# A change to a kernel

A Trainium2 kernel in raw Bass. Each change is traced through the code before it is run; then its result is given, and at the end why.

## The inputs

The reference program's inputs, by name, type and shape:

~~~text
x: float32 [2, 256, 96, 96]
L0_conv_w_a: float32 [9, 256, 3, 3]
L0_conv_w_b: float32 [9, 256, 3, 3]
L0_conv_w_c: float32 [9, 256, 3, 3]
L0_conv_w_d: float32 [9, 256, 3, 3]
L0_conv_w_proj: float32 [256, 1280, 1, 1]
L0_conv_b_proj: float32 [256]
L0_conv_gn_gamma: float32 [256]
L0_conv_gn_beta: float32 [256]
L0_ffn_router_w: float32 [8, 256]
L0_ffn_w1: float32 [8, 256, 256]
L0_ffn_b1: float32 [8, 256]
L0_ffn_w2: float32 [8, 256, 256]
L0_ffn_b2: float32 [8, 256]
~~~

## The kernel

This version passes the check below. Parts that the changes do not touch are left out, as marked.

~~~python
from contextlib import ExitStack
import numpy as np
import concourse.bass as bass
from concourse import mybir
ALU = mybir.AluOpType
ACT = mybir.ActivationFunctionType
AX = mybir.AxisListType
F32 = mybir.dt.float32
F32R = mybir.dt.float32r
F16 = mybir.dt.float16
I32 = mybir.dt.int32
ds = bass.ds
IMAGES, C, H, W = 2, 256, 96, 96
CC = C // 128
PIX = H * W
# ... lines 16 to 19 left out
RT = 48
# ... lines 21 to 24 left out
R = 4
T = R * W
# ... lines 27 to 34 left out
CLASSES = 16
UNITS1 = 16
STEPS = UNITS1 + 3 * CLASSES
# ... lines 38 to 41 left out
E = 8
TC = 384
TT = TC // 128
TP = 2 * TT
CPAIRS = PIX // (2 * TC)
# ... lines 47 to 49 left out
HELD = 3
# ... lines 51 to 55 left out
S = 256
CAP = PIX + S
ETILES = PIX * TOP // S + E
STREAM = IMAGES * ETILES
XC = C + 4
MARK = C
# ... lines 62 to 72 stand in the diff
    return (np.asarray(values)[None, :] == np.arange(n)[:, None]).astype(np.float16)
def pixel_codes():
    y, x = np.divmod(np.arange(PIX), W)
# ... lines 76 to 108 left out
KIN = (112, 120, 108, 128)
# ... lines 110 to 137 left out
def build(nc, a):
    with ExitStack() as ctx:
        def sbuf(on, name, shape, dt=F32):
            return on.enter_context(nc.sbuf_tensor(name, shape, dt))
        def psum(on, name, shape, dt=F32):
            return on.enter_context(nc.psum_tensor(name, shape, dt))
        def sem(name):
            return ctx.enter_context(nc.semaphore(name))
        def sems(names):
            return [sem(n) for n in names.split()]
# ... lines 148 to 150 left out
        xs_dram = nc.dram_tensor("expert_in", [XROWS, XC], F32).ap()
        ys_dram = nc.dram_tensor("expert_out", [TOP * TOKENS + IMAGES * 2 * E * S, C], F32).ap()
        w_dram = nc.dram_tensor("expert_weights", [2, 128, E, 2, CC * C], F32).ap()
# ... lines 154 to 166 left out
        before = sbuf(ctx, "before", [128, 2, 128], F16)
# ... lines 168 to 190 left out
        with ExitStack() as r1:
            r_res = sbuf(r1, "r_res", [128, TP, C])
# ... lines 193 to 195 left out
            r_rstd = sbuf(r1, "r_rstd", [128, 2, TP])
            r_more = sbuf(r1, "r_more", [128, 2, TP])
            r_nmr = sbuf(r1, "r_nmr", [128, 2, TP])
# ... lines 199 to 209 left out
        with ExitStack() as r1:
# ... lines 211 to 217 left out
            with ExitStack() as r2:
                ones = sbuf(r2, "ones", [128, 128])
            rows_st = sbuf(r1, "rows_st", [W, 2, R, 2, C], F16)
            xc_hi = sbuf(r1, "xc_hi", [128, 2, CC, T], F32R)
            xc_lo = sbuf(r1, "xc_lo", [128, 2, CC, T], F32R)
            g_rows = sbuf(r1, "g_rows", [W, 2, R, 3, NB, 3 * TAPS])
            stats = sbuf(r1, "stats", [128, 2, 4, 6])
            mv = sbuf(r1, "mv", [128, 2, 4, 2])
            std = sbuf(r1, "std", [128, 2, 4])
# ... lines 227 to 235 stand in the diff
            bias_parts0 = sbuf(r1, "bias_parts0", [128, 2, ETILES, E])
        r_ln = sbuf(ctx, "r_ln", [128, HELD, TP, XC])
# ... lines 238 to 241 left out
        conv = ExitStack()
        patches = sbuf(conv, "patches", [128, RING, 8 * 2 * C], F16)
        bands = sbuf(conv, "bands", [128, 2, 2, 2 * HALF], F16)
        cat_hi = sbuf(conv, "cat_hi", [128, 2, CC, 2 * HALF], F32R)
        cat_lo = sbuf(conv, "cat_lo", [128, 2, CC, 2 * HALF], F32R)
# ... lines 247 to 252 stand in the diff
        filt_t = sbuf(conv, "filt_t", [KF, PIX], F16)
        sel = sbuf(conv, "sel", [KF, NB, 9, 128], F16)
        conv.close()
        w1_now = sbuf(ctx, "w1_now", [128, 2, 2, CC, C], F32R)
        e_x = sbuf(ctx, "e_x", [128, EX, S // 128, XC])
        w1 = sbuf(ctx, "w1", [128, E, 2, CC * C], F32R)
        sbuf(ctx, "to_y_acc", [128, 416], mybir.dt.uint8)
        e_act = sbuf(ctx, "e_act", [128, 2, CC, S])
# ... lines 261 to 277 left out
        w2 = sbuf(ctx, "w2", [128, E, 2, CC * C], F32R)
# ... lines 279 to 305 left out
        ident_in, bias_in, first_in, consts_in, phase_left, phase_entered = sems(
            "ident_in bias_in first_in consts_in phase_left phase_entered")
        w_loaded, wp_loaded, w_hi_done, w_lo_done, pads_zeroed = sems(
            "w_loaded wp_loaded w_hi_done w_lo_done pads_zeroed")
        x_loaded = sems("x_loaded0 x_loaded1")
        rows_stored = sems("rows_stored0 rows_stored1")
        tok_ready, mv_done, std_done, rstd_done, nmr_done = sems(
            "tok_ready mv_done std_done rstd_done nmr_done")
        xn_done, rows_hi_done, rows_done, ch_ready, xc_hi_done, xc_done = sems(
            "xn_done rows_hi_done rows_done ch_ready xc_hi_done xc_done")
        product_ready, product_kept, taps_centre, taps_near, taps_added = sems(
            "product_ready product_kept taps_centre taps_near taps_added")
        c_consts_in, shift_loaded = sems("c_consts_in shift_loaded")
        f_taken, f_max, f_dve, f_sub, f_exp, f_hi_done, f_split, ft_copied = sems(
            "f_taken f_max f_dve f_sub f_exp f_hi_done f_split ft_copied")
        band_ready, band_hi_done, band_done = sems("band_ready band_hi_done band_done")
        out_ready, cat_hi_done, cat_done, proj_done, y_added = sems(
            "out_ready cat_hi_done cat_done proj_done y_added")
        y_stored = sem("y_stored")
        patch_loaded = sems("patch_loaded0 patch_loaded1 patch_loaded2")
        patch_pooled = sems("patch_pooled0 patch_pooled1 patch_pooled2")
        gn_dve, gn_act, gn_pe = sems("gn_dve gn_act gn_pe")
        r_loaded = sems("r_loaded0 r_loaded1 r_loaded2")
        r_stored = sems("r_stored0 r_stored1")
        r_relu, r_x1, r_tok, r_kept, r_stat, r_moment, r_dev, r_rst, r_factor, r_lnd, r_resd = sems(
            "r_relu r_x1 r_tok r_kept r_stat r_moment r_dev r_rst r_factor r_lnd r_resd")
        r_read, r_picked, r_eith, r_ranked, r_based, r_spread, r_placed = sems(
# ... lines 333 to 339 stand in the diff
        e_loaded = sems("e_loaded0 e_loaded1 e_loaded2")
        e_turned, e_hi_done, e_lo_done, e_used, w_ready, w_hi_ready, e_first, e_act_done = sems(
            "e_turned e_hi_done e_lo_done e_used w_ready w_hi_ready e_first e_act_done")
        h_hi_done, h_lo_done, e_second, e_out_done = sems("h_hi_done h_lo_done e_second e_out_done")
        e_scattered = sems("e_scattered0 e_scattered1 e_scattered2 e_scattered3")
        o_loaded = sems("o_loaded0 o_loaded1 o_loaded2 o_loaded3")
        res_loaded = sem("res_loaded")
        o_first, o_summed, o_turned, o_copied = sems("o_first o_summed o_turned o_copied")
        o_stored = sems("o_stored0 o_stored1")
# ... lines 349 to 364 left out
        def after(eng, signal, count):
            if count > 0:
                eng.wait_ge(signal, count)
# ... lines 368 to 407 left out
        def kind(s):
            return 0 if s < UNITS1 else 1 + (s - UNITS1) % 3
        def strip(s):
            return s // 2, s % 2
        def grid(s):
            return (s - UNITS1) // 3 // 4, (s - UNITS1) // 3 % 4
        def parts(s):
            return 3 if kind(s) == 3 else 2
        def unit(s):
            if s <= UNITS1:
                return 4 * s
            n, b = divmod(s - UNITS1, 3)
            return 4 * UNITS1 + 14 * n + 4 * b
# ... lines 421 to 432 stand in the diff
            def __init__(self, ticks, relu_from, add_from):
                self.ticks = ticks[:SLOTS]
                turn = lambda first, late: {self.ticks[2 * b + first] + late: b for b in range(BLOCKS) if 2 * b + first >= 0}
                self.relu, self.add = turn(*relu_from), turn(*add_from)
                self.slot = {u: k for k, u in enumerate(self.ticks)}
                self.pair_end = {self.ticks[TP * p + TP - 1]: p for p in range(CPAIRS)}
                self.pair_rank = {self.ticks[TP * p + RANK_AT]: p for p in range(CPAIRS)}
# ... lines 440 to 443 left out
        plans = (Schedule(conv_ticks, (-2, 2), (-1, 1)), Schedule(expert_ticks, (-3, 1), (-3, 3)))
        def ranked_in(k):
            return (k - RANK_AT) // TP if k >= RANK_AT and (k - RANK_AT) % TP == 0 else None
        def slots_before(r, k):
            return r * SLOTS_KEPT + sum(i < ITILES or ranked_in(i) is not None for i in range(k))
        SLOTS_KEPT = sum(i < ITILES or ranked_in(i) is not None for i in range(SLOTS))
# ... lines 450 to 456 stand in the diff
            return 16 * sum(1 if early(k) else 2 for k in range(g % OB, g + 1, OB))
# ... lines 458 to 462 left out
        def halves(s):
            return (384, 192) if kind(s) == 3 else (HALF, HALF)
# ... lines 465 to 497 left out
        def free_first_patches(eng, m):
# ... lines 499 to 503 left out
            eng.wait_ge(pads_zeroed, 16 * 4 * IMAGES)
# ... lines 505 to 529 left out
        def _(sp):
            sp.dma_start(ident[:], a["k_ident"]).then_inc(ident_in, 16)
            for k in range(2):
                sp.dma_start(x_in[:, k], x_dram[0, :, :, k * T:(k + 1) * T]).then_inc(x_loaded[k], 16)
# ... lines 534 to 537 left out
                     (before[:], a["k_before"]), (region[:], a["k_region"]), (token[:], a["k_token"]),
                     (etiles[:], a["k_etiles"]), (b1[:], a["b1"]))
# ... lines 540 to 545 stand in the diff
                    sp.dma_start(dst, rows_st[:, k % 2].rearrange("p r z c -> p r (z c)")).then_inc(rows_stored[k % 2], 16)
                for k in range(GROUPS):
                    if k >= 2:
                        sp.wait_ge(tok_ready, m * GROUPS + k - 1)
                    if m or k >= 2:
                        sp.dma_start(x_in[:, k % 2], x_dram[m, :, :, k * T:(k + 1) * T]).then_inc(x_loaded[k % 2], 16)
                    if k == 2:
                        sp.dma_start(shift[:], a["k_shift"]).then_inc(shift_loaded, 16)
                    if m == 0 and 3 <= k < 3 + len(later):
                        dst, src = later[k - 3]
# ... lines 556 to 561 stand in the diff
                for n in range(loads(0)):
                    if not second_queue(0, n):
# ... lines 564 to 566 left out
                sp.wait_ge(pads_zeroed, 16 * 4 * IMAGES)
                leave(sp)
                enter(sp, m * (2 * N_ENG) + 2 * N_ENG)
                def load_patches(s):
                    if s >= RING:
                        sp.wait_ge(out_ready, m * UNITS + unit(s - RING + 1))
# ... lines 573 to 575 left out
                def store_rows_of(ry, n):
                    o, i = divmod(n, 3)
                    if n % 3 == 0:
                        sp.wait_ge(y_added, 4 * (m * Y_UNITS + UNITS1 + 4 * ry + 4))
# ... lines 580 to 582 left out
                def store_residual(g):
                    sp.wait_ge(r_resd, TT * (g + 1))
                    half = g % 2 * TT
# ... lines 586 to 602 stand in the diff
                        store_residual(kept)
# ... lines 604 to 624 stand in the diff
                kept += 1
            for n in range((STEPS - UNITS1 - 18 + 1) // 2, 18):
                store_rows_of(n // 6, n % 6)
            def fill_ends(r):
                sp.wait_ge(tabled, r * TABLE_ALL + TABLE_ENDS)
                for e in range(E):
                    first = r * XBLOCK + e * CAP
                    end = sp.value_load(region_end[0:1, r, e:e + 1], min_val=first, max_val=first + PIX)
                    sp.dma_start(xs_dram[ds(end, S)], a["k_fill"][r, e]).then_inc(filled, 16)
                sp.wait_ge(filled, 16 * E * (IMAGES + r + 1))
                for u in range(HELD):
                    sp.wait_ge(r_scattered[u], 16 * TP * TOP * (CPAIRS // HELD) * (r + 1))
                sp.wait_ge(tabled, (r + 1) * TABLE_ALL)
            def load_tile(n):
# ... lines 639 to 643 left out
                sp.dma_start(e_x[:, n % EX].rearrange("p j c -> p (j c)"),
                             xs_dram[ds(row, S)].rearrange("(p j) c -> p (j c)", p=128)).then_inc(e_loaded[n % EX], 16)
            def load_outputs(g):
                n = g % OB
                if g == GROUPS_OUT:
                    for u in range(EO):
                        sp.wait_ge(e_scattered[u], 16 * (S // 128) * STREAM // EO)
# ... lines 651 to 656 left out
            sp.wait_ge(out_ready, UNITS + unit(62))
# ... lines 658 to 660 left out
            for n in range(EX, STREAM):
# ... lines 662 to 665 left out
                if n == STREAM - 2 * EARLY:
                    for u in range(2):
                        sp.wait_ge(r_stored[u], 16 * ALL_PAIRS)
# ... lines 669 to 979 left out
        def _(act):
# ... lines 981 to 1010 left out
            def keep_slot(r, k):
                p = r * CPAIRS + k // TP
                if k < ITILES:
# ... lines 1014 to 1016 left out
                    if k % TP == 0 and p >= HELD:
                        act.wait_ge(r_scattered[p % HELD], 16 * TP * TOP * (p // HELD))
# ... lines 1019 to 1033 left out
            def residual(p, i):
                if i == 0:
                    act.wait_ge(r_factor, p + 1)
                if i % TT == 0:
                    after(act, r_stored[i // TT], 16 * p)
                act.activation(r_res[:, i], r_ln[:, p % HELD, i, 0:C], ACT.Identity,
                               bias=r_nmr[:, p % 2, i:i + 1], scale=r_more[:, p % 2, i:i + 1]).then_inc(r_resd, 1)
            def norm_tile(p, i):
                act.activation(r_ln[:, p % HELD, i, 0:C], r_ln[:, p % HELD, i, 0:C], ACT.Identity,
                               bias=r_nmr[:, p % 2, i:i + 1], scale=r_rstd[:, p % 2, i:i + 1]).then_inc(r_lnd, 1)
            def routing(r, u):
                plan = plans[r]
# ... lines 1046 to 1048 left out
                k = plan.slot.get(u - 1)
                if k is not None:
                    keep_slot(r, k)
                b = plan.relu.get(u)
                if b is not None:
                    relu_block(r * BLOCKS + b)
                p = plan.pair_end.get(u - 4)
                if p is not None:
# ... lines 1057 to 1066 stand in the diff
                N = m * GROUPS
                if m:
# ... lines 1069 to 1080 left out
                def keep_products(k, r):
                    after(act, taps_added, N + k - 1)
                    n = unit_at["tap", m, k, r]
                    act.wait_ge(product_ready, n + 1)
                    act.activation(g_rows[:, k % 2, r].rearrange("p i b k -> p (i b k)"),
                                   ps_a[0:W, n % BANKS, 0:GCOL], ACT.Copy).then_inc(product_kept, 1)
# ... lines 1087 to 1092 stand in the diff
                    n = unit_at["own", m, k, o]
                    act.wait_ge(product_ready, n + 1)
                    act.activation(y_acc[:, o, k * T:(k + 1) * T], ps_a[:, n % BANKS, 0:T], ACT.Identity,
# ... lines 1096 to 1099 left out
                def keep_filters(b, h):
                    n = unit_at["turned", m, b, h]
                    act.wait_ge(product_ready, n + 1)
# ... lines 1103 to 1112 stand in the diff
                        deviation(k + 1)
                    if k:
                        keep_own(k - 1, 0)
                        if turned is not None:
# ... lines 1117 to 1156 left out
                def band_hi(s, j):
                    k, first, n = KIN[kind(s)], j * halves(s)[0], halves(s)[j]
                    act.wait_ge(band_ready, 2 * (m * STEPS + s) + j + 1)
                    act.activation(bands[0:k, s % 2, 0, first:first + n], ps_b[0:k, 0:n], ACT.Relu).then_inc(band_hi_done, 1)
                def cat(s, c, j):
                    n = unit(s) + c * parts(s) + j
# ... lines 1163 to 1172 stand in the diff
                        load_block(j)
                    act.wait_ge(gn_dve, 9)
                band_hi(0, 0)
                band_hi(0, 1)
                for s in range(STEPS):
                    if s + 1 < STEPS:
                        band_hi(s + 1, 0)
                    for n in range(CC * parts(s)):
                        cat(s, n // parts(s), n % parts(s))
                        if n == 1 and s + 1 < STEPS:
                            band_hi(s + 1, 1)
                        if m and s == 0 and n == 3:
                            relu_block(0)
                        if m and s == 1 and n == 3:
# ... lines 1187 to 1199 stand in the diff
                act.activation(e_hi[:, n % 2], ps_x[:, n % 2], ACT.Copy).then_inc(e_hi_done, 1)
            def hidden(n):
                u = n % 2
                r, i = divmod(n, ETILES)
# ... lines 1204 to 1208 left out
                act.activation(h_hi[:, u], e_act[:, u], ACT.Copy).then_inc(h_hi_done, 1)
            def weights_hi(n):
# ... lines 1211 to 1214 left out
                act.activation(w1_now[:, u:u + 1, 0].rearrange("p u c f -> p u (c f)"), w1[:, ds(e, 1), 0], ACT.Copy).then_inc(w_hi_ready, 1)
# ... lines 1216 to 1218 left out
            def write_out(g):
# ... lines 1220 to 1224 left out
                act.activation(o_out[:, u], ps_t[:, bank, :, 0:TC], ACT.Copy).then_inc(o_copied, 1)
                act.wait_ge(o_copied, g + 1)
                act.dma_start(out_dram[r, :, :, i * TC:(i + 1) * TC], o_out[:, u]).then_inc(o_stored[u], 16)
            def load_outputs(g):
                n = g % OB
                if g == 0:
                    act.wait_ge(tabled, IMAGES * TABLE_ALL)
                    for u in range(2):
                        act.wait_ge(r_stored[u], 16 * ALL_PAIRS)
                    for u in range(HELD):
                        act.wait_ge(r_scattered[u], 16 * TP * TOP * (ALL_PAIRS // HELD))
                    for u in range(EO):
                        act.wait_ge(e_scattered[u], 16 * (S // 128) * ETILES // EO)
                after(act, o_summed, g - OB + 1)
                act.dma_start(o_y[:, n].rearrange("p k z c -> p k (z c)"),
                              ys_dram[g * 2 * TC:(g + 1) * 2 * TC].rearrange("(k p z) c -> p k (z c)", k=TT, p=128)
                              ).then_inc(o_loaded[n], 16)
                act.dma_start(o_acc[:, n].rearrange("p k c -> p (k c)"), res_dram[g]).then_inc(o_loaded[n], 16)
# ... lines 1243 to 1249 stand in the diff
            act.wait_ge(y_pooled, 16 * 6)
            for j in range(RY):
# ... lines 1252 to 1255 left out
            for n in range(STREAM):
# ... lines 1257 to 1272 left out
                if n + 2 == ETILES:
                    act.wait_ge(tabled, IMAGES * TABLE_ALL)
# ... lines 1275 to 1293 left out
        def _(dve):
# ... lines 1295 to 1300 left out
            def weights_lo(n):
# ... lines 1302 to 1304 left out
                dve.tensor_tensor(flat(w[:, 1]), stage, flat(w[:, 0]).bitcast(F32), ALU.subtract).then_inc(w_lo_done, 1)
# ... lines 1306 to 1352 left out
            def choose(r, i, part):
# ... lines 1354 to 1356 left out
                if part == 0:
                    raw = r_raw[:, p % 2].rearrange("p (t e) -> p t e", e=E)
                    dve.wait_ge(r_factor, p + 1)
                    dve.tensor_tensor(r_pick[:, 0], raw, every(r_rstd[:, p % 2]), ALU.mult).then_inc(r_read, 1)
# ... lines 1361 to 1377 left out
                elif part == 4:
# ... lines 1379 to 1381 left out
                    dve.tensor_tensor(r_either[:, 0:TP], chosen[:, 0], chosen[:, 1], ALU.add).then_inc(r_eith, 1)
# ... lines 1383 to 1388 left out
            def place(r, i, part):
# ... lines 1390 to 1392 left out
                if part == 0:
                    dve.wait_ge(r_kept, slots_before(r, TP * i + RANK_AT + 1))
                    after(dve, started, r)
                    dve.tensor_tensor(r_slot[:], counts[:, 0:TP], next_slot[:].rearrange("p (o e) -> p o e", o=1)
                                      .broadcast_to([128, TP, E]), ALU.add).then_inc(r_spread, 1)
                    dve.wait_ge(r_spread, 3 * p + 1)
                    dve.tensor_tensor(next_slot[:], next_slot[:], counts[:, TP], ALU.add).then_inc(r_based, 1)
                elif part == 1:
                    dve.tensor_copy(marks[:, :, MARK], r_mark[:, p % 2])
                    dve.tensor_copy(marks[:, :, MARK + 1], token[:, p * TP:(p + 1) * TP])
                    dve.tensor_tensor(r_slot_of[:].rearrange("p a t e -> p a (t e)"),
                                      r_chosen[:, p % 2].rearrange("p a t e -> p a (t e)"),
                                      r_slot[:].rearrange("p (a t) e -> p a (t e)", a=1).broadcast_to([128, TOP, TP * E]),
                                      ALU.mult).then_inc(r_spread, 1)
                else:
                    dve.wait_ge(r_spread, 3 * p + 2)
                    dve.tensor_reduce(r_pos_f[:].rearrange("p a t -> p (a t)"),
# ... lines 1410 to 1415 stand in the diff
                done[0] += 1
                dve.wait_ge(tabled, done[0])
            def tables(r, part):
# ... lines 1419 to 1421 left out
                if part == 0:
                    dve.wait_ge(r_based, (r + 1) * CPAIRS)
                    if r == 0:
                        dve.wait_ge(r_scattered[0], 16 * TP * TOP * (CPAIRS // HELD))
# ... lines 1426 to 1460 left out
            def first_biases(r):
                one, each = (bias_parts0[:, 0], tables1.ge[:])[r], (bias_parts0[:, 1], bias_parts1[:])[r]
                if r == 0:
                    dve.wait_ge(r_scattered[1], 16 * TP * TOP * (CPAIRS // HELD))
# ... lines 1465 to 1470 left out
            def routing(r, u):
                plan = plans[r]
# ... lines 1473 to 1475 left out
                k = plan.slot.get(u - 2)
                if k is not None and k < ITILES:
                    moments(r, k)
                p = plan.pair_end.get(u - 5)
                if p is not None:
                    deviations(r * CPAIRS + p)
                for part in range(6):
# ... lines 1483 to 1488 stand in the diff
                        place(r, p, part)
                for part in range(5):
                    if plan.pair_rank.get(u - 4 - 2 * part) == CPAIRS - 1:
                        tables(r, part)
            for m in range(IMAGES):
# ... lines 1494 to 1510 left out
                def factors(k):
# ... lines 1512 to 1514 left out
                    dve.scalar_tensor_tensor(out=nmr[0:W, k % 2], in0=mv[0:W, k % 2, :, 0], scalar=-1.0, in1=rstd[0:W, k % 2],
                                             op0=ALU.mult, op1=ALU.mult).then_inc(nmr_done, 1)
                nine = lambda z: z.rearrange("p (g k) -> p g k", k=TAPS)
                rows = lambda z: z.rearrange("p (r b k) -> p r b k", r=R2, b=NB)
                def lower(b):
# ... lines 1520 to 1522 left out
                    dve.tensor_tensor(rows(f_low[:, u]), rows(ps_a[0:W, n % BANKS, 0:R2 * FCOL]), taps[:, row:row + R2, :, 1, :],
                                      ALU.add).then_inc(f_taken, 1)
# ... lines 1525 to 1527 left out
                    dve.tensor_tensor(nine(f_low[:, u]), nine(f_low[:, u]), fred[:, 2 * u].unsqueeze(2).broadcast_to([W, R2 * NB, TAPS]),
                                      ALU.subtract).then_inc(f_sub, 1)
                def weights(b):
# ... lines 1531 to 1533 left out
                    dve.tensor_reduce(fred[:, 1], nine(f_low[:, b % 2]), AX.X, ALU.add).then_inc(f_dve, 1)
# ... lines 1535 to 1537 left out
                    dve.scalar_tensor_tensor(out=nine(f_low[:, b % 2]), in0=nine(f_low[:, b % 2]), scalar=SCALE,
                                             in1=fred[:, 3].unsqueeze(2).broadcast_to([W, R2 * NB, TAPS]),
                                             op0=ALU.mult, op1=ALU.mult).then_inc(f_dve, 1)
                    dve.wait_ge(f_dve, base + 3)
                    if b:
                        dve.wait_ge(product_ready, unit_at["turned", m, b - 1, 1] + 1)
                    filters = f_low[:, b % 2].rearrange("p (r f) -> p r f", r=R2)
# ... lines 1545 to 1550 stand in the diff
                        statistics(k + 1)
                    dve.wait_ge(xc_hi_done, N + k + 1)
                    dve.tensor_tensor(xc_lo[:, u], ps_ch[:, :, 0:T], xc_hi[:, u].bitcast(F32),
                                      ALU.subtract).then_inc(xc_done, 1)
# ... lines 1555 to 1557 left out
                    after(dve, rows_stored[u], 16 * (m * (GROUPS // 2) + k // 2))
                    dve.tensor_scalar(rows_st[:, u, :, 0], xn[:, u], SCALE, None, ALU.mult).then_inc(rows_hi_done, 1)
                    if summed_in(k) is not None:
                        lower(summed_in(k))
                    if weighed_in(k) is not None:
                        weights(weighed_in(k))
# ... lines 1564 to 1569 stand in the diff
                    weights_lo(0)
                    weights_lo(1)
# ... lines 1572 to 1582 left out
                def band_lo(s, j):
                    k, first, n = KIN[kind(s)], j * halves(s)[0], halves(s)[j]
                    dve.wait_ge(band_hi_done, 2 * (m * STEPS + s) + j + 1)
                    dve.scalar_tensor_tensor(out=bands[0:k, s % 2, 1, first:first + n], in0=ps_b[0:k, 0:n], scalar=0.0,
                                             in1=bands[0:k, s % 2, 0, first:first + n],
                                             op0=ALU.max, op1=ALU.subtract).then_inc(band_done, 1)
                def split(s, c, j):
                    n = unit(s) + c * parts(s) + j
                    dve.wait_ge(cat_hi_done, m * UNITS + n + 1)
                    dve.scalar_tensor_tensor(out=cat_pixels(cat_lo[:, s % 2, c], s, j), in0=out_pixels(ps_o[:, n % 2], s),
                                             scalar=UNSCALE, in1=cat_pixels(cat_hi[:, s % 2, c].bitcast(F32), s, j),
                                             op0=ALU.mult, op1=ALU.subtract).then_inc(cat_done, 1)
                def add(s, o, half):
                    if s == UNITS1 + 2 and o == 0 and half == 0:
                        dve.wait_ge(y_added, 4 * (m * Y_UNITS + UNITS1))
                    dve.wait_ge(proj_done, 4 * (m * STEPS + s) + 2 * o + half + 1)
                    here = grid_pixels(y_acc[:, o], s, half)
                    dve.tensor_tensor(here, chunk_pixels(ps_y[:, o, half, 0:HALF], s), here, ALU.add).then_inc(y_added, 1)
                def seen(ry, n):
                    o, i = n // 6, n % 6
                    if n == 0:
                        dve.wait_ge(y_added, 4 * (m * Y_UNITS + UNITS1 + 4 * ry + 4))
# ... lines 1605 to 1607 left out
                def adds(s, o):
# ... lines 1609 to 1618 stand in the diff
                band_lo(0, 0)
                band_lo(0, 1)
                for s in range(STEPS):
                    if s + 1 < STEPS:
                        band_lo(s + 1, 0)
                    for n in range(CC * parts(s)):
                        split(s, n // parts(s), n % parts(s))
                        if n == 1 and s + 1 < STEPS:
                            band_lo(s + 1, 1)
                        if m and s == 1 and n == 0:
                            add_block(0)
                        if m:
# ... lines 1631 to 1639 stand in the diff
                            seen(ry, 2 * late + n)
                for o in range(CC):
                    adds(STEPS - 1, o)
# ... lines 1643 to 1646 left out
            dve.memset(r_ln[:, 0, :, MARK:XC], 0.0)
            dve.drain()
            def input_lo(n):
# ... lines 1650 to 1652 left out
                dve.tensor_tensor(e_lo[:, u], ps_x[:, u], e_hi[:, u].bitcast(F32), ALU.subtract).then_inc(e_lo_done, 1)
                if r:
                    dve.wait_ge(e_scattered[n % EO], 16 * (S // 128) * ((n - ETILES) // EO + 1))
                dve.scalar_tensor_tensor(out=e_dest[:, i], in0=e_x[:, x, :, MARK], scalar=erank[r][:, i:i + 1],
                                         in1=e_x[:, x, :, MARK + 1], op0=ALU.is_gt, op1=ALU.add).then_inc(e_used, 1)
            def weights(n):
# ... lines 1659 to 1662 left out
                dve.tensor_copy(w1_now[:, u:u + 1, 1].rearrange("p u c f -> p u (c f)"), w1[:, ds(e, 1), 1]).then_inc(w_ready, 1)
            def hidden_lo(n):
                u = n % 2
                dve.wait_ge(h_hi_done, n + 1)
                dve.tensor_tensor(h_lo[:, u], e_act[:, u], h_hi[:, u].bitcast(F32), ALU.subtract).then_inc(h_lo_done, 1)
            def output(n):
# ... lines 1669 to 1675 left out
                dve.tensor_tensor(e_out[:, n % EO], ps_2[:, u], b2[:, ds(e, 1)].broadcast_to([128, S // 128, C]),
                                  ALU.add).then_inc(e_out_done, 1)
# ... lines 1678 to 1682 left out
            def gates(r):
# ... lines 1684 to 1693 left out
                dve.tensor_tensor(gate[:, 1, here], soft1[:, 5], soft1[:, 2], ALU.mult).then_inc(gate_done, 1)
            def weigh_first(g):
# ... lines 1696 to 1701 left out
                for k in range(TT):
                    t = g * TT + k
                    rest = res_early[:, g - GROUPS_OUT, k] if early(g) else o_acc[:, n, k]
                    dve.scalar_tensor_tensor(out=o_acc[:, n, k], in0=o_y[:, n, k, 0], scalar=gate[:, 0, t:t + 1],
                                             in1=rest, op0=ALU.mult, op1=ALU.add).then_inc(o_first, 1)
            def weigh_second(g):
                n = g % OB
                after(dve, o_turned, g - 1)
                for k in range(TT):
                    t = g * TT + k
                    dve.wait_ge(o_first, t + 1)
# ... lines 1713 to 1719 stand in the diff
            input_lo(1)
            first_biases(0)
            dve.memset(r_ln[:, 1, :, MARK:XC], 0.0)
# ... lines 1723 to 1753 left out
        def _(pool):
# ... lines 1755 to 1761 left out
            def scatter_rows(p, q):
                if q == 0:
                    pool.wait_ge(r_placed, p + 1)
                    pool.wait_ge(r_lnd, TP * (p + 1))
                for k in range(4 * q, 4 * q + 4):
                    t, z = divmod(k, TOP)
                    pool.indirect_dma_start(out=xs_dram, out_offset=bass.IndirectOffsetOnAxis(ap=r_pos[:, p % HELD, z, t:t + 1], axis=0),
                                            in_=r_ln[:, p % HELD, t], in_offset=None).then_inc(r_scattered[p % HELD], 16)
            for m in range(IMAGES):
# ... lines 1771 to 1775 left out
                for k in range(GROUPS):
                    n, u = m * GROUPS + k, k % 2
                    def add(i, b, nb):
                        row, end = k * R + PAD - (i - 1) * (DILS[b] if i != 1 else 0), 0
                        while end < R:
                            at_row, first = (row + end) % RT, end
# ... lines 1782 to 1879 left out
~~~

## The check

Each version is built for the chip and then run in the instruction-level simulator with its race detector on. The run must end, and the outputs must be finite and agree with the reference within bounds. A version can fail by a data race, a semaphore race, a deadlock, NaN or inf, wrong values, a read of memory that it has not written, or a refusal by the build. The simulator fills memory that was never written with NaN and refuses most reads of bytes that still belong to an earlier tile.

## Change 1, to the kernel above

~~~diff
--- before.py
+++ after.py
@@ -62,11 +62,13 @@
 XBLOCK = E * CAP + E * S
 XROWS = IMAGES * XBLOCK
 EARLY = 5
+EARLY_W = 3
 BIG = 1e30
 OB = 4
 EX = 3
 EO = 4
 GROUPS_OUT = PIX // TC
+WS_LEN = 8 * CC * C
 def at(start, n, step=1):
     return slice(start, start + (n - 1) * step + 1, step)
 def one_hot(values, n):
@@ -227,9 +229,6 @@
             rstd = sbuf(r1, "rstd", [128, 2, 4])
             nmr = sbuf(r1, "nmr", [128, 2, 4])
         with ExitStack() as r1:
-            ws_in = sbuf(r1, "ws_in", [128, 2, 2, CC * C])
-            ws_out = sbuf(r1, "ws_out", [128, 2, 2, 2, CC * C], F32R)
-        with ExitStack() as r1:
             tables0 = Tables(r1, "tables0")
         with ExitStack() as r1:
             sbuf(r1, "first_held", [128, TP, XC])
@@ -247,6 +246,11 @@
         with ExitStack() as r1:
             wg_stage = sbuf(r1, "wg_stage", [128, CC * GCOL])
             wp_stage = sbuf(r1, "wp_stage", [128, 5 * CC * C])
+        with ExitStack() as r1:
+            sbuf(r1, "first_own", [128, PIX - WS_LEN], F32)
+            ws_in = sbuf(r1, "ws_in", [128, 4, WS_LEN // 4])
+            sbuf(r1, "second_own", [128, PIX - WS_LEN], F32)
+            ws_out = sbuf(r1, "ws_out", [128, 2, 2, 2, CC * C], F32R)
         y_acc = sbuf(conv, "y_acc", [128, CC, PIX])
         ident16 = sbuf(conv, "ident16", [W, W], F16)
         wp = sbuf(conv, "wp", [128, 2, 4 * CC, C], F32R)
@@ -333,7 +337,9 @@
             "r_read r_picked r_eith r_ranked r_based r_spread r_placed")
         rs_ready, rs_done = sems("rs_ready rs_done")
         r_scattered = sems("r_scattered0 r_scattered1 r_scattered2")
-        ws_loaded, ws_hi, ws_lo, ws_stored = sems("ws_loaded ws_hi ws_lo ws_stored")
+        ws_hi, ws_lo = sems("ws_hi ws_lo")
+        ws_loaded = sems("ws_loaded0 ws_loaded1 ws_loaded2 ws_loaded3")
+        ws_stored = sems("ws_stored0 ws_stored1")
         y_pooled, filled, tabled, started = sems("y_pooled filled tabled started")
         w_loaded_1, w_loaded_2, b2_loaded = sems("w_loaded_1 w_loaded_2 b2_loaded")
         b1_steps, gate_exp, gate_steps, gate_done = sems("b1_steps gate_exp gate_steps gate_done")
@@ -421,12 +427,7 @@
         UNITS = unit(STEPS)
         RANK_AT = TP + 4
         SLOTS = RANK_AT + TP * (CPAIRS - 1) + 1
-        conv_ticks = list(range(unit(2) + 1, unit(UNITS1), 3))
-        for s_ in range(UNITS1, STEPS):
-            first = 2 if kind(s_) == 1 and s_ > UNITS1 else 1
-            conv_ticks += [unit(s_) + first]
-            if kind(s_) == 3:
-                conv_ticks += [unit(s_) + 5]
+        conv_ticks = [unit(2) + 1 + 13 * k_ // 4 for k_ in range(SLOTS)]
         step_of_tick = [s_ for s_ in range(STEPS) for n_ in range(CC * parts(s_))]
         expert_ticks = [4 * 3 + (7 * k_ + 1) // 2 for k_ in range(SLOTS)]
         class Schedule:
@@ -450,7 +451,7 @@
         ALL_PAIRS, ALL_BLOCKS = IMAGES * CPAIRS, IMAGES * BLOCKS
         TABLE_ENDS, TABLE_ALL = 1, 21
         def split_step(i):
-            return 4 + 6 * i
+            return 3 + i + i // 3
         def early(g):
             return GROUPS_OUT <= g < GROUPS_OUT + EARLY
         def out_loads(g):
@@ -540,6 +541,10 @@
             leave(sp)
             for m in range(IMAGES):
                 enter(sp, m * (2 * N_ENG) + N_ENG)
+                def fill_rest(i):
+                    r, e = divmod(i, E)
+                    first = r * XBLOCK + E * CAP + e * S
+                    sp.dma_start(xs_dram[first:first + S], a["k_fill"][r, E + e]).then_inc(filled, 16)
                 def store_rows(k):
                     sp.wait_ge(rows_done, m * GROUPS + k + 1)
                     dst = rows_dram[m, XPAD + k * R:XPAD + (k + 1) * R, 1:1 + W].rearrange("r x c -> x r c")
@@ -556,6 +561,8 @@
                         sp.dma_start(dst, src).then_inc(consts_in, 16)
                     if k >= 4:
                         store_rows(k - 4)
+                    if m and 4 <= k < 4 + IMAGES * E:
+                        fill_rest(k - 4)
                 for k in range(GROUPS - 4, GROUPS):
                     store_rows(k)
                 free_first_patches(sp, m)
@@ -586,17 +593,6 @@
                     sp.dma_start(res_dram[g], r_res[:, half:half + TT].rearrange("p k c -> p (k c)")).then_inc(r_stored[g % 2], 16)
                 def residual_step(g):
                     return step_of_tick[plans[0].kept(g // 2, g % 2)]
-                def load_weights(i):
-                    after(sp, ws_lo, i - 1)
-                    sp.dma_start(ws_in[:, i % 2], a[("w1", "w2")[i // 4]].rearrange("p (e c) -> p e c", e=E)[:, i % 4 * 2:i % 4 * 2 + 2]
-                                 ).then_inc(ws_loaded, 16)
-                def store_weights(i):
-                    sp.wait_ge(ws_lo, i + 1)
-                    sp.dma_start(w_dram[i // 4, :, i % 4 * 2:i % 4 * 2 + 2], ws_out[:, i % 2].bitcast(F32)).then_inc(ws_stored, 16)
-                def fill_rest(i):
-                    r, e = divmod(i, E)
-                    first = r * XBLOCK + E * CAP + e * S
-                    sp.dma_start(xs_dram[first:first + S], a["k_fill"][r, E + e]).then_inc(filled, 16)
                 kept = 0
                 for s in range(STEPS):
                     while m and kept < 2 * CPAIRS and residual_step(kept) + 3 <= s:
@@ -604,21 +600,12 @@
                         kept += 1
                     if s:
                         load_patches(s)
-                    if not m:
-                        for i in range(8):
-                            if s == split_step(i) - 3:
-                                load_weights(i)
-                            if s == split_step(i) + 2:
-                                store_weights(i)
-                        if 20 <= s < 20 + 2 * IMAGES * E and s % 2 == 0:
-                            fill_rest((s - 20) // 2)
                     behind = s - UNITS1 - 18
                     if behind >= 0 and behind % 2 == 0:
                         store_rows_of(behind // 12, behind % 12 // 2)
                 if not m:
                     for n in range((STEPS - UNITS1 - 18 + 1) // 2, 24):
                         store_rows_of(n // 6, n % 6)
-                    sp.wait_ge(ws_stored, 16 * 8)
                     leave(sp)
             while kept < 2 * CPAIRS:
                 store_residual(kept)
@@ -1057,10 +1044,10 @@
                     deviate(r * CPAIRS + p)
                 for i in range(TP):
                     p = plan.pair_end.get(u - 6 - 2 * i)
-                    if p is not None:
+                    if p is not None and not r:
                         residual(r * CPAIRS + p, i)
                     p = plan.pair_end.get(u - 7 - 2 * i)
-                    if p is not None:
+                    if p is not None and not r:
                         norm_tile(r * CPAIRS + p, i)
             for m in range(IMAGES):
                 enter(act, m * (2 * N_ENG) + N_ENG)
@@ -1087,6 +1074,9 @@
                 def keep_own(k, o):
                     if m and k == 0 and o == 0:
                         act.wait_ge(y_stored, 16 * 24 * m)
+                    if m == 0 and k == (PIX - WS_LEN) // T and o == 0:
+                        for u in range(2):
+                            act.wait_ge(ws_stored[u], 16 * 4)
                     if m == 0 and k == 0 and o == 0:
                         act.wait_ge(bias_in, 16)
                         act.wait_ge(w_lo_done, 3)
@@ -1103,10 +1093,30 @@
                     col = b * (R2 * W) + h * (R2 * W // 2)
                     act.activation(filt_t[0:2 * FCOL, col:col + R2 * W // 2], ps_ft[0:2 * FCOL, n % BANKS, 0:R2 * W // 2],
                                    ACT.Copy).then_inc(product_kept, 1)
+                def load_weights(i):
+                    after(act, ws_lo, i - 3)
+                    act.dma_start(ws_in[:, i % 4].rearrange("p (e c) -> p e c", e=2),
+                                  a[("w1", "w2")[i // 4]].rearrange("p (e c) -> p e c", e=E)[:, i % 4 * 2:i % 4 * 2 + 2]
+                                  ).then_inc(ws_loaded[i % 4], 16)
+                def weights_split(i):
+                    act.wait_ge(ws_loaded[i % 4], 16 * (i // 4 + 1))
+                    after(act, ws_stored[i % 2], 16 * (i // 2))
+                    act.activation(ws_out[:, i % 2, :, 0], ws_in[:, i % 4].rearrange("p (e c) -> p e c", e=2), ACT.Copy).then_inc(ws_hi, 1)
+                def store_weights(i):
+                    act.wait_ge(ws_lo, i + 1)
+                    act.dma_start(w_dram[i // 4, :, i % 4 * 2:i % 4 * 2 + 2], ws_out[:, i % 2].bitcast(F32)).then_inc(ws_stored[i % 2], 16)
                 def step(k):
                     turned = turned_in(k)
                     act.wait_ge(ch_ready, N + k + 1)
                     act.activation(xc_hi[:, k % 2], ps_ch[:, :, 0:T], ACT.Copy).then_inc(xc_hi_done, 1)
+                    for i in range(8):
+                        if not m and k == split_step(i) + 1:
+                            store_weights(i)
+                        if not m and k == split_step(i) - 2:
+                            load_weights(i)
+                    for i in range(8):
+                        if not m and k == split_step(i):
+                            weights_split(i)
                     if k:
                         keep_products(k - 1, 2)
                     if k + 1 < GROUPS:
@@ -1163,10 +1173,6 @@
                     act.wait_ge(out_ready, m * UNITS + n + 1)
                     act.activation(cat_pixels(cat_hi[:, s % 2, c], s, j), out_pixels(ps_o[:, n % 2], s), ACT.Copy,
                                    scale=UNSCALE).then_inc(cat_hi_done, 1)
-                def weights_split(i):
-                    act.wait_ge(ws_loaded, 16 * (i + 1))
-                    after(act, ws_stored, 16 * (i - 1))
-                    act.activation(ws_out[:, i % 2, :, 0], ws_in[:, i % 2], ACT.Copy).then_inc(ws_hi, 1)
                 if m:
                     act.wait_ge(y_stored, 16 * 24)
                     for j in range(RY):
@@ -1187,13 +1193,13 @@
                             load_block(RY)
                         if m:
                             routing(0, unit(s) + n)
-                    for i in range(8):
-                        if not m and s == split_step(i):
-                            weights_split(i)
                 if not m:
                     leave(act)
+            act.dma_start(w1[:, 0:EARLY_W].rearrange("p e z c -> p (e z c)").bitcast(F32),
+                          w_dram[0, :, 0:EARLY_W].rearrange("p e z c -> p (e z c)")).then_inc(w_loaded_1, 16)
             act.wait_ge(proj_done, 4 * IMAGES * STEPS)
-            act.dma_start(w1[:].rearrange("p e z c -> p (e z c)").bitcast(F32), w_dram[0].rearrange("p e z c -> p (e z c)")).then_inc(w_loaded_1, 16)
+            act.dma_start(w1[:, EARLY_W:E].rearrange("p e z c -> p (e z c)").bitcast(F32),
+                          w_dram[0, :, EARLY_W:E].rearrange("p e z c -> p (e z c)")).then_inc(w_loaded_1, 16)
             act.dma_start(w2[:].rearrange("p e z c -> p (e z c)").bitcast(F32), w_dram[1].rearrange("p e z c -> p (e z c)")).then_inc(w_loaded_2, 16)
             def input_hi(n):
                 act.wait_ge(e_turned, n + 1)
@@ -1243,7 +1249,7 @@
             act.wait_ge(tabled, TABLE_ALL)
             input_hi(0)
             input_hi(1)
-            act.wait_ge(w_loaded_1, 16)
+            act.wait_ge(w_loaded_1, 32)
             weights_hi(0)
             weights_hi(1)
             act.wait_ge(y_stored, 16 * (24 + 18))
@@ -1410,6 +1416,16 @@
                                       r_slot_of[:].rearrange("p a t e -> p (a t) e"), AX.X, ALU.add).then_inc(r_spread, 1)
                     dve.wait_ge(r_spread, 3 * p + 3)
                     dve.tensor_copy(r_pos[:, p % HELD], r_pos_f[:]).then_inc(r_placed, 1)
+            def residual(p, i):
+                if i == 0:
+                    dve.wait_ge(r_factor, p + 1)
+                if i % TT == 0:
+                    dve.wait_ge(r_stored[i // TT], 16 * p)
+                dve.tensor_scalar(r_res[:, i], r_ln[:, p % HELD, i, 0:C], r_more[:, p % 2, i:i + 1], r_nmr[:, p % 2, i:i + 1],
+                                  ALU.mult, ALU.add).then_inc(r_resd, 1)
+            def norm_tile(p, i):
+                dve.tensor_scalar(r_ln[:, p % HELD, i, 0:C], r_ln[:, p % HELD, i, 0:C], r_rstd[:, p % 2, i:i + 1],
+                                  r_nmr[:, p % 2, i:i + 1], ALU.mult, ALU.add).then_inc(r_lnd, 1)
             done = [0]
             def table_step(ins):
                 ins.then_inc(tabled, 1)
@@ -1483,6 +1499,13 @@
                     p = plan.pair_end.get(u - 6 - part // 2)
                     if p is not None:
                         choose(r, p, part)
+                for i in range(TP):
+                    p = plan.pair_end.get(u - 6 - 2 * i)
+                    if p is not None and r:
+                        residual(r * CPAIRS + p, i)
+                    p = plan.pair_end.get(u - 7 - 2 * i)
+                    if p is not None and r:
+                        norm_tile(r * CPAIRS + p, i)
                 for part in range(3):
                     p = plan.pair_rank.get(u - 2 - part)
                     if p is not None:
@@ -1545,6 +1568,10 @@
                     dve.tensor_copy(f16[:, :, 0], filters).then_inc(f_hi_done, 1)
                     dve.wait_ge(f_hi_done, done + 1)
                     dve.tensor_tensor(f16[:, :, 1], filters, f16[:, :, 0], ALU.subtract).then_inc(f_split, 1)
+                def weights_rest(i):
+                    dve.wait_ge(ws_hi, i + 1)
+                    dve.tensor_tensor(ws_out[:, i % 2, :, 1], ws_in[:, i % 4].rearrange("p (e c) -> p e c", e=2),
+                                      ws_out[:, i % 2, :, 0].bitcast(F32), ALU.subtract).then_inc(ws_lo, 1)
                 def step(k):
                     u = k % 2
                     if k + 1 < GROUPS:
@@ -1564,6 +1591,9 @@
                     dve.wait_ge(rows_hi_done, N + k + 1)
                     dve.scalar_tensor_tensor(out=rows_st[:, u, :, 1], in0=xn[:, u], scalar=SCALE, in1=rows_st[:, u, :, 0],
                                              op0=ALU.mult, op1=ALU.subtract).then_inc(rows_done, 1)
+                    for i in range(8):
+                        if not m and k == split_step(i):
+                            weights_rest(i)
                 statistics(0)
                 factors(0)
                 if m == 0:
@@ -1609,10 +1639,6 @@
                     if s >= 0 and last_branch(s):
                         for half in range(2):
                             add(s, o, half)
-                def weights_rest(i):
-                    dve.wait_ge(ws_hi, i + 1)
-                    dve.tensor_tensor(ws_out[:, i % 2, :, 1], ws_in[:, i % 2], ws_out[:, i % 2, :, 0].bitcast(F32),
-                                      ALU.subtract).then_inc(ws_lo, 1)
                 if m:
                     dve.memset(r_ln[:, :, :, MARK:XC], 0.0)
                     dve.memset(r_either[:], 0.0)
@@ -1631,9 +1657,6 @@
                             routing(0, unit(s) + n)
                         if n in (1, 3):
                             adds(s - 1, n // 2)
-                    for i in range(8):
-                        if not m and s == split_step(i):
-                            weights_rest(i)
                     ry, late = divmod(s - UNITS1 - 13, 12)
                     if s >= UNITS1 + 13 and late < 6:
                         for n in range(2):
@@ -1713,7 +1736,7 @@
                     last = dve.scalar_tensor_tensor(out=o_sum[:, g % 2, k], in0=o_y[:, n, k, 1], scalar=gate[:, 1, t:t + 1],
                                                     in1=o_acc[:, n, k], op0=ALU.mult, op1=ALU.add)
                 last.then_inc(o_summed, 1)
-            dve.wait_ge(w_loaded_1, 16)
+            dve.wait_ge(w_loaded_1, 32)
             weights(0)
             weights(1)
             input_lo(0)
~~~

### Trace

**Step 1. The diff in order.**
- Constants: `EARLY_W = 3`, and `WS_LEN = 8 * CC * C` = 4096.
- SBUF: `ws_in` (four slots) and `ws_out` move from an early stack into the space later taken by `y_acc`, behind spacers `first_own` and `second_own`.
- Semaphores: `ws_loaded` becomes four, `ws_stored` two.
- `conv_ticks` becomes `unit(2) + 1 + 13 * k_ // 4`; `split_step` becomes `3 + i + i // 3`.
- SP: `fill_rest` moves to the row phase of m=1; the weight loads, stores and the `ws_stored` wait go.
- ACT: `residual` and `norm_tile` run only for r=0. Weight load, split and store join the row `step`. `keep_own` waits on `ws_stored`. The `w1` load is cut in two, the first part ahead of the `proj_done` wait.
- DVE: takes `residual` and `norm_tile` for r=1, and `weights_rest` joins the row `step`. Waits on `w_loaded_1` go to 32.

**Step 2. Where do the new weight buffers lie?** `y_acc` is [128, 2, 9216] floats, 18432 in all. The new stack is 5120 + 4096 + 5120 + 2*2*2*512 = 4096, again 18432. So `ws_in` is `y_acc[:, 0, 5120:]` and `ws_out` is `y_acc[:, 1, 5120:]`. `wp_stage`, 2560 floats, and `wg_stage` start at the same base; `CC * GCOL` is 162*NB, so even NB=4 gives 648, and the two end below 5120. No space is added.

**Step 3. Can `keep_own` overwrite weights in use?** T=384, so `(PIX - WS_LEN) // T` is 13. k=12 ends at 4992; k=13 covers 4992 to 5375 and is the first to overlap. It runs in `step(14)`, o=0 ahead of o=1, and waits for 64 on both `ws_stored`. Splits fall at 3, 4, 5, 7, 8, 9, 11, 12, so the last store is issued at step 13, on the same queue before the wait. There are four stores per parity, so 64 is reachable and means all landed. Each store waited `ws_lo`, so the reads of `ws_in` are over too.

**Step 4. The weight ring by hand.** Loads fall at steps 1, 2, 3, 5, 6, 7, 9, 10.
- i=0: load at step 1, split at 3 after `ws_loaded[0]` ≥ 16, DVE rest at 3, store at 4 after `ws_lo` ≥ 1.
- i=4: load at step 6 waits `ws_lo` ≥ 1, freeing slot 0. The split at 8 waits `ws_loaded[0]` ≥ 32 and `ws_stored[0]` ≥ 32, from stores 0 and 2 at steps 4 and 6.
- i=7: load at 10 waits `ws_lo` ≥ 4; split at 12 waits `ws_stored[1]` ≥ 48, from stores 1, 3, 5 at 5, 8, 10.

Store i reads the high half that ACT wrote. Its `ws_lo` wait follows DVE's wait on `ws_hi`, so completion is covered. The Trainium skill's DMA page warns against two transfers in flight filling one count; each slot here has its own semaphore and its next transfer is gated. Shapes are [128,2,512] on all sides.

**Step 5. Can ACT and DVE block each other here?** ACT in step k+1 waits for DVE's end of step k. DVE's `weights_rest` needs `ws_hi`, which ACT issues early in step k. The printed DVE waits in step k (`xc_hi_done`, `rows_hi_done`) come from step k, and `rows_stored` at index `k // 2` needs `store_rows(k-2)`, which SP issues after `tok_ready` k+1, already needed by `statistics(k + 1)`. The waits inside `lower`, some of those inside `weights` and the PE's order are left out, so this closes on the waits named only.

**Step 6. The early `w1` load.** The source is `w_dram[0]`; ACT itself waited both `ws_stored` in m=0, so removing SP's wait loses nothing. The destination: after `w1_now` (8192 bytes) and `e_x` (6240), `w1[:, 0:3]` spans 14432 to 26720 from the conv base. `patches` has 8192 bytes per slot and three `patch_loaded` semaphores, so `bands` begins at 24576. With HALF=288 (`halves` sums to 576), `cat_hi` begins at 29184, beyond the load. So the load touches patches and part of bands, not the operands `proj_done` protects. ACT's last `cat` waited `out_ready` at `2*UNITS`, after which PE has read every patch and band; DVE's `band_done` preceded that. Does the base have something ahead of it? SP's `e_x` load after `unit(62)` fits exactly patch slot 1, whose last step is 61, which agrees with these offsets. Both parts total 32 and all printed waits ask for 32.

**Step 7. New ticks.** SLOTS = 10 + 66 + 1 = 77. The first tick is 9, the middle k=38 gives 132, the last 9 + 247 = 256, with UNITS = 288. The smallest gap is 3; the old list had 3 as well. The last pair end is index 71, tick 239; its last `norm_tile` is at 256. The last rank gives `place` up to 260 and `tables` part 4 at 256 + 4 + 8 = 268. All fall within 288. A block's add at `ticks[2b-1] + 1` comes before `ticks[2b]`. Residual work takes 12 ticks from end+6 to end+17 and pairs are 19 or 20 apart. SP's store at residual step + 3 has passed only `load_patches` waits for units already finished, so ACT's `r_stored` wait is met. The pool's scatter schedule is left out.

**Step 8. `fill_rest` moved.** For m=1, k = 4 to 19 of 24 gives 16 fills, the same total. `fill_ends` still waits `16 * E * (IMAGES + r + 1)`. The rows start at `E * CAP`, apart from those used per expert.

**Step 9. Do two engines now increment `r_resd` ambiguously?** ACT makes the first 72, DVE later ones. Could DVE's pair 12 meet SP's wait for 72? DVE waits `r_factor` ≥ 13, which follows statistics of slots that ACT kept in r=1, after all its r=0 residuals on a strict FIFO queue. `r_lnd` follows likewise. That closes the doubt.

**Step 10. DVE's `residual` and `norm_tile`.** `tensor_scalar` gives x*`r_more` + `r_nmr`, the same affine; pointer scalars are F32 [128,1], and all operands are in SBUF. `r_factor` covers the scalars as it did for ACT. `r_stored[i // TT]` ≥ 16*p protects `r_res`. `norm_tile(p, i)` is issued one tick after `residual(p, i)` on the same engine, as it was on ACT; the pool waits `r_lnd`, and ACT refills after `r_scattered`. Could DVE's wait on `r_stored` starve SP? The next pair's residual comes 21 ticks, about five tiles, later; the SP lines that issue those stores are left out.

**Step 11. Weighing.** No fault follows from the printed lines. The riskiest new access is ACT's `y_acc` write over the weight buffers, closed by `act.wait_ge(ws_stored[u], 16 * 4)`; next is the early `w1` load, closed by the last `out_ready` wait. What remains is a cycle through unseen waits in steps 5, 7 or 10. The forecast is a pass.

Verdict before the run: it passes the check (chance of passing: 75 in 100).

### Result

The version passed the check. It also gave the right result on a Trainium2 chip.

## Why change 1 passed

A near version failed with a semaphore race:

~~~text
SemaphoreRace: Activation (I-33542) waits for semaphore $187 ws_loaded >= 16, which can be met by Activation (I-33490) (incremented it to 16) and also by Activation (I-33540) (incremented it to 48): on hardware the wait may pass after either.
~~~

From that version to this one:

~~~diff
--- before.py
+++ after.py
@@ -338,5 +338,7 @@
         rs_ready, rs_done = sems("rs_ready rs_done")
         r_scattered = sems("r_scattered0 r_scattered1 r_scattered2")
-        ws_loaded, ws_hi, ws_lo, ws_stored = sems("ws_loaded ws_hi ws_lo ws_stored")
+        ws_hi, ws_lo = sems("ws_hi ws_lo")
+        ws_loaded = sems("ws_loaded0 ws_loaded1 ws_loaded2 ws_loaded3")
+        ws_stored = sems("ws_stored0 ws_stored1")
         y_pooled, filled, tabled, started = sems("y_pooled filled tabled started")
         w_loaded_1, w_loaded_2, b2_loaded = sems("w_loaded_1 w_loaded_2 b2_loaded")
@@ -1074,5 +1076,6 @@
                         act.wait_ge(y_stored, 16 * 24 * m)
                     if m == 0 and k == (PIX - WS_LEN) // T and o == 0:
-                        act.wait_ge(ws_stored, 16 * 8)
+                        for u in range(2):
+                            act.wait_ge(ws_stored[u], 16 * 4)
                     if m == 0 and k == 0 and o == 0:
                         act.wait_ge(bias_in, 16)
@@ -1095,12 +1098,12 @@
                     act.dma_start(ws_in[:, i % 4].rearrange("p (e c) -> p e c", e=2),
                                   a[("w1", "w2")[i // 4]].rearrange("p (e c) -> p e c", e=E)[:, i % 4 * 2:i % 4 * 2 + 2]
-                                  ).then_inc(ws_loaded, 16)
+                                  ).then_inc(ws_loaded[i % 4], 16)
                 def weights_split(i):
-                    act.wait_ge(ws_loaded, 16 * (i + 1))
-                    after(act, ws_stored, 16 * (i - 1))
+                    act.wait_ge(ws_loaded[i % 4], 16 * (i // 4 + 1))
+                    after(act, ws_stored[i % 2], 16 * (i // 2))
                     act.activation(ws_out[:, i % 2, :, 0], ws_in[:, i % 4].rearrange("p (e c) -> p e c", e=2), ACT.Copy).then_inc(ws_hi, 1)
                 def store_weights(i):
                     act.wait_ge(ws_lo, i + 1)
-                    act.dma_start(w_dram[i // 4, :, i % 4 * 2:i % 4 * 2 + 2], ws_out[:, i % 2].bitcast(F32)).then_inc(ws_stored, 16)
+                    act.dma_start(w_dram[i // 4, :, i % 4 * 2:i % 4 * 2 + 2], ws_out[:, i % 2].bitcast(F32)).then_inc(ws_stored[i % 2], 16)
                 def step(k):
                     turned = turned_in(k)
~~~

The riskiest place is the prefetch of weights. ACT issues loads 0, 1 and 2 at steps 1, 2 and 3, and the load loop of step 3 precedes `weights_split(0)`, so three DMAs can be in flight.

In the near version all of them raised one `ws_loaded`, and split 0 waited for 16. The message names that wait, I-33542, met by I-33490 (to 16) or I-33540 (to 48): likely loads 0 and 2. The count did not say which load had landed. The DMA skill page states the rule: one semaphore per in-flight slot, because another DMA's early engine completions can fill the count.

Here `ws_loaded[i % 4]` gives each slot its own. Load i+4 waits `ws_lo` ≥ i+1, which follows the split that consumed load i, so one semaphore never has two loads pending. `ws_stored[i % 2]` is safe likewise: split i waits `16 * (i // 2)`, every earlier store of that parity, before store i can be issued. The message does not name `ws_stored`; that the single one would have raced too was not run.

`act.wait_ge(ws_stored[u], 16 * 4)` then protects the buffers from the `y_acc` write at k=13.

The trace in hindsight. The forecast was right. Step 4 decided it: separate slot semaphores are what the near version lacked.

Four side claims are false. Step 7, "the old list had 3 as well": the old smallest gap was 2, from 63 (end of the `range`) to 65 (`unit(16)` + 1). Step 6, "fits exactly patch slot 1": `e_x` takes 6240 of 8192 bytes, 8192 to 14432, and lies inside the slot; only the wait for `unit(62)` matches that slot. Step 4, "Shapes are [128,2,512] on all sides": the store moves [128,2,2,512] on both sides. Step 7, "only `load_patches` waits": from step 34 on SP also passes `store_rows_of`, which waits on `y_added`.

Steps 5, 7, 9 and 10 rest partly on left-out lines (PE order, `kept`, the `r_factor` producer, SP's last stores); Step 6 infers RING and HALF, and Step 10's "about five tiles" is a guess. The run ended, which settles the doubt about a cycle.

To carry over. When a change prefetches several DMAs ahead of a wait that counts only some of them, check that each in-flight slot has its own semaphore and that the slot's next DMA is issued only after the wait for the previous count, or after the increments which that wait counts.
